# Experts stage, final combine: staging of the expert output rows in SBUF and the queues that load them

A Trainium2 kernel in raw Bass, reviewed for correctness before it was run.

## The reference

~~~python
import numpy as np
import jax
import jax.numpy as jnp
def _softmax(x, axis=-1):
    return jax.nn.softmax(x, axis=axis)
def _gelu(x):
    return jax.nn.gelu(x, approximate=True)
def _silu(x):
    return jax.nn.silu(x)
def _sigmoid(x):
    return jax.nn.sigmoid(x)
def _layernorm(x, axis=-1, eps=1e-05):
    m = jnp.mean(x, axis=axis, keepdims=True)
    v = jnp.var(x, axis=axis, keepdims=True)
    return (x - m) / jnp.sqrt(v + eps)
def _scatter_add(tgt, idx, src, axis=0):
    return tgt.at[idx].add(src)
def _segment_sum(src, seg, n):
    return jax.ops.segment_sum(src, seg, n)
kernel_name = 'mk_decoder_preln_d1_seqx_r4_07fc2c'
def setup_inputs(seed: int=0):
    np.random.seed(seed)
    _w = jnp.asarray
    def _rec_inputs():
        import jax
        import jax.numpy as jnp
        _rk = jax.random.key(seed)
        x = -0.0003929 + 0.9999 * jax.random.normal(jax.random.fold_in(_rk, 1), (4, 512, 256), jnp.float32)
        _lenS = 512 - jax.random.randint(jax.random.fold_in(_rk, 7), (4,), 0, max(1, 512 // 4) + 1, jnp.int32)
        _lenS2 = 1024 - jax.random.randint(jax.random.fold_in(_rk, 8), (4,), 0, max(1, 1024 // 4) + 1, jnp.int32)
        _ctx_768P = jax.random.normal(jax.random.fold_in(_rk, 11), (4, 16, 192), jnp.float32)
        _ctx_768c = jax.random.dirichlet(jax.random.fold_in(_rk, 511), 0.3 * jnp.ones((16,), jnp.float32), (4, 1024))
        _ctx_768t = jnp.einsum('bsk,bkd->bsd', _ctx_768c, _ctx_768P)
        _ctx_768t = _ctx_768t * jax.lax.rsqrt(jnp.mean(jnp.square(_ctx_768t)) + 1e-12) * 0.953939
        ctx_768 = 0.00095986 + 0.999812 * (_ctx_768t + 0.3 * jax.random.normal(jax.random.fold_in(_rk, 611), (4, 1024, 192), jnp.float32))
        _validS = jnp.arange(512)[None, :] < _lenS[:, None]
        _validS2 = jnp.arange(1024)[None, :] < _lenS2[:, None]
        _causal = jnp.tril(jnp.ones((512, 512), dtype=bool))
        mask_BxS2_bf1 = jnp.ones((4, 1024), dtype=bool)
        return (x, ctx_768, mask_BxS2_bf1)
    x, ctx_768, mask_BxS2_bf1 = _rec_inputs()
    def _L0_attn_setup():
        import jax, jax.numpy as jnp
        import numpy as np
        B, L, D_MODEL, H, HD, FD = (1, 256, 256, 16, 64, 64)
        EPS = 1e-12
        def _heads(t):
            b, l, _ = t.shape
            return t.reshape(b, l, H, HD).transpose(0, 2, 1, 3)
        def _feature_map(t, K):
            f = jnp.einsum('hdf,bhld->bhlf', K, t)
            feats = jnp.concatenate([jax.nn.softmax(f, axis=-1), jax.nn.softmax(-f, axis=-1)], axis=-1)
            return jnp.maximum(feats, EPS)
        key = jax.random.key(seed)
        ks = jax.random.split(key, 7)
        s = 1.0 / np.sqrt(D_MODEL)
        return {'x': jax.random.normal(ks[0], (B, L, D_MODEL), jnp.float32), 'Wq': jax.random.normal(ks[1], (D_MODEL, H * HD), jnp.float32) * s, 'Wk': jax.random.normal(ks[2], (D_MODEL, H * HD), jnp.float32) * s, 'Wv': jax.random.normal(ks[3], (D_MODEL, H * HD), jnp.float32) * s, 'Wo': jax.random.normal(ks[4], (H * HD, D_MODEL), jnp.float32) * s, 'Kq': jax.random.normal(ks[5], (H, HD, FD), jnp.float32) * (1.0 / np.sqrt(HD)), 'Kk': jax.random.normal(ks[6], (H, HD, FD), jnp.float32) * (1.0 / np.sqrt(HD))}
    _L0_attn_all = _L0_attn_setup()
    _L0_attn_in = {k: v for k, v in _L0_attn_all.items() if k in ('Wq', 'Wk', 'Wv', 'Wo', 'Kq', 'Kk')}
    del _L0_attn_all
    def _L0_xattn_setup():
        import jax, jax.numpy as jnp
        import numpy as np
        DIM = 256
        CTX_DIM = 192
        HEADS = 16
        key = jax.random.key(seed)
        ks = jax.random.split(key, 7)
        B, N, M = (4, 1024, 64)
        x = jax.random.normal(ks[0], (B, N, DIM), dtype=jnp.float32)
        context = jax.random.normal(ks[1], (B, M, CTX_DIM), dtype=jnp.float32)
        context_mask = jnp.ones((B, M), dtype=bool)
        s_d = 1.0 / np.sqrt(DIM)
        s_c = 1.0 / np.sqrt(CTX_DIM)
        Wq = jax.random.normal(ks[2], (DIM, DIM), dtype=jnp.float32) * s_d
        Wk = jax.random.normal(ks[3], (CTX_DIM, DIM), dtype=jnp.float32) * s_c
        Wv = jax.random.normal(ks[4], (CTX_DIM, DIM), dtype=jnp.float32) * s_c
        Wo = jax.random.normal(ks[5], (DIM, DIM), dtype=jnp.float32) * s_d
        return {'x': x, 'context': context, 'context_mask': context_mask, 'Wq': Wq, 'Wk': Wk, 'Wv': Wv, 'Wo': Wo}
    _L0_xattn_all = _L0_xattn_setup()
    _L0_xattn_in = {k: v for k, v in _L0_xattn_all.items() if k in ('Wq', 'Wk', 'Wv', 'Wo')}
    del _L0_xattn_all
    def _L0_ffn_setup():
        import jax, jax.numpy as jnp
        import numpy as np
        DIM = 256
        E = 8
        K = 2
        EPS = 1e-05
        def _ln(x, g, b):
            mu = jnp.mean(x, axis=-1, keepdims=True)
            var = jnp.mean(jnp.square(x - mu), axis=-1, keepdims=True)
            return (x - mu) * jax.lax.rsqrt(var + EPS) * g + b
        key = jax.random.key(seed)
        ks = jax.random.split(key, 8)
        H = 2 * DIM
        s_in = 1.0 / np.sqrt(DIM)
        s_h = 1.0 / np.sqrt(H)
        return {'x': jax.random.normal(ks[0], (2, 512, DIM), dtype=jnp.float32), 'gate_w': jax.random.uniform(ks[1], (DIM, E), minval=-s_in, maxval=s_in, dtype=jnp.float32), 'w1': jax.random.uniform(ks[2], (E, DIM, H), minval=-s_in, maxval=s_in, dtype=jnp.float32), 'b1': jax.random.uniform(ks[3], (E, H), minval=-s_in, maxval=s_in, dtype=jnp.float32), 'ln1_g': jnp.ones((E, H), dtype=jnp.float32), 'ln1_b': jnp.zeros((E, H), dtype=jnp.float32), 'w2': jax.random.uniform(ks[4], (E, H, DIM), minval=-s_h, maxval=s_h, dtype=jnp.float32), 'b2': jax.random.uniform(ks[5], (E, DIM), minval=-s_h, maxval=s_h, dtype=jnp.float32), 'ln_g': jnp.ones((DIM,), dtype=jnp.float32), 'ln_b': jnp.zeros((DIM,), dtype=jnp.float32)}
    _L0_ffn_all = _L0_ffn_setup()
    _L0_ffn_in = {k: v for k, v in _L0_ffn_all.items() if k in ('gate_w', 'w1', 'b1', 'ln1_g', 'ln1_b', 'w2', 'b2', 'ln_g', 'ln_b')}
    del _L0_ffn_all
    return {'x': x, 'ctx_768': ctx_768, 'mask_BxS2_bf1': mask_BxS2_bf1, 'L0_attn_Wq': _L0_attn_in['Wq'], 'L0_attn_Wk': _L0_attn_in['Wk'], 'L0_attn_Wv': _L0_attn_in['Wv'], 'L0_attn_Wo': _L0_attn_in['Wo'], 'L0_attn_Kq': _L0_attn_in['Kq'], 'L0_attn_Kk': _L0_attn_in['Kk'], 'L0_xattn_Wq': _L0_xattn_in['Wq'], 'L0_xattn_Wk': _L0_xattn_in['Wk'], 'L0_xattn_Wv': _L0_xattn_in['Wv'], 'L0_xattn_Wo': _L0_xattn_in['Wo'], 'L0_ffn_gate_w': _L0_ffn_in['gate_w'], 'L0_ffn_w1': _L0_ffn_in['w1'], 'L0_ffn_b1': _L0_ffn_in['b1'], 'L0_ffn_ln1_g': _L0_ffn_in['ln1_g'], 'L0_ffn_ln1_b': _L0_ffn_in['ln1_b'], 'L0_ffn_w2': _L0_ffn_in['w2'], 'L0_ffn_b2': _L0_ffn_in['b2'], 'L0_ffn_ln_g': _L0_ffn_in['ln_g'], 'L0_ffn_ln_b': _L0_ffn_in['ln_b']}
def reference(x, ctx_768, mask_BxS2_bf1, L0_attn_Wq, L0_attn_Wk, L0_attn_Wv, L0_attn_Wo, L0_attn_Kq, L0_attn_Kk, L0_xattn_Wq, L0_xattn_Wk, L0_xattn_Wv, L0_xattn_Wo, L0_ffn_gate_w, L0_ffn_w1, L0_ffn_b1, L0_ffn_ln1_g, L0_ffn_ln1_b, L0_ffn_w2, L0_ffn_b2, L0_ffn_ln_g, L0_ffn_ln_b):
    import jax
    import jax.numpy as jnp
    def _L0_attn_ref(x, Wq, Wk, Wv, Wo, Kq, Kk):
        import jax, jax.numpy as jnp
        import numpy as np
        B, L, D_MODEL, H, HD, FD = (1, 256, 256, 16, 64, 64)
        EPS = 1e-12
        def _heads(t):
            b, l, _ = t.shape
            return t.reshape(b, l, H, HD).transpose(0, 2, 1, 3)
        def _feature_map(t, K):
            f = jnp.einsum('hdf,bhld->bhlf', K, t)
            feats = jnp.concatenate([jax.nn.softmax(f, axis=-1), jax.nn.softmax(-f, axis=-1)], axis=-1)
            return jnp.maximum(feats, EPS)
        q = _heads(x @ Wq)
        k = _heads(x @ Wk)
        v = _heads(x @ Wv)
        qf = _feature_map(q, Kq)
        kf = _feature_map(k, Kk)
        kv = jnp.cumsum(kf[:, :, :, None, :] * v[..., None], axis=2)
        o = jnp.einsum('bhlf,bhldf->bhld', qf, kv)
        z = jnp.einsum('bhlf,bhlf->bhl', qf, jnp.cumsum(kf, axis=2)) + EPS
        o = o / z[..., None]
        y = o.transpose(0, 2, 1, 3).reshape(x.shape[0], x.shape[1], H * HD)
        return y @ Wo
    def _L0_xattn_ref(x, context, context_mask, Wq, Wk, Wv, Wo):
        import jax, jax.numpy as jnp
        import numpy as np
        DIM = 256
        CTX_DIM = 192
        HEADS = 16
        B, N, _ = x.shape
        M = context.shape[1]
        hd = DIM // HEADS
        scale = hd ** (-0.5)
        q = (x @ Wq).reshape(B, N, HEADS, hd).transpose(0, 2, 1, 3)
        k = (context @ Wk).reshape(B, M, HEADS, hd).transpose(0, 2, 1, 3)
        v = (context @ Wv).reshape(B, M, HEADS, hd).transpose(0, 2, 1, 3)
        scores = jnp.einsum('bhid,bhjd->bhij', q, k) * scale
        max_neg = -jnp.finfo(scores.dtype).max
        scores = jnp.where(context_mask[:, None, None, :], scores, max_neg)
        attn = jax.nn.softmax(scores, axis=-1)
        out = jnp.einsum('bhij,bhjd->bhid', attn, v)
        out = out.transpose(0, 2, 1, 3).reshape(B, N, DIM)
        return out @ Wo
    def _L0_ffn_ref(x, gate_w, w1, b1, ln1_g, ln1_b, w2, b2, ln_g, ln_b):
        import jax, jax.numpy as jnp
        import numpy as np
        DIM = 256
        E = 8
        K = 2
        EPS = 1e-05
        def _ln(x, g, b):
            mu = jnp.mean(x, axis=-1, keepdims=True)
            var = jnp.mean(jnp.square(x - mu), axis=-1, keepdims=True)
            return (x - mu) * jax.lax.rsqrt(var + EPS) * g + b
        shape = x.shape
        xf = x.reshape(-1, shape[-1])
        gates = jax.nn.softmax(xf @ gate_w, axis=-1)
        topw, topi = jax.lax.top_k(gates, K)
        topw = topw / jnp.sum(topw, axis=-1, keepdims=True)
        combine = jnp.sum(topw[:, :, None] * jax.nn.one_hot(topi, E, dtype=xf.dtype), axis=1)
        h = jnp.einsum('td,edh->teh', xf, w1) + b1
        h = _ln(h, ln1_g, ln1_b)
        h = jax.nn.gelu(h, approximate=False)
        y = jnp.einsum('teh,ehd->ted', h, w2) + b2
        out = jnp.einsum('ted,te->td', y, combine)
        out = _ln(out + xf, ln_g, ln_b)
        return out.reshape(shape)
    x = x + _L0_attn_ref(_layernorm(x, axis=-1), L0_attn_Wq, L0_attn_Wk, L0_attn_Wv, L0_attn_Wo, L0_attn_Kq, L0_attn_Kk)
    x = x + _L0_xattn_ref(_layernorm(x, axis=-1), ctx_768, mask_BxS2_bf1, L0_xattn_Wq, L0_xattn_Wk, L0_xattn_Wv, L0_xattn_Wo)
    x = x + _L0_ffn_ref(_layernorm(x, axis=-1), L0_ffn_gate_w, L0_ffn_w1, L0_ffn_b1, L0_ffn_ln1_g, L0_ffn_ln1_b, L0_ffn_w2, L0_ffn_b2, L0_ffn_ln_g, L0_ffn_ln_b)
    return x
_drawn_inputs = setup_inputs
def setup_inputs(seed=0):
    import zlib
    import numpy as np
    out = dict(_drawn_inputs(seed))
    spreads = {'L0_ffn_ln1_g': (1.0, 0.556),
     'L0_ffn_ln1_b': (0.0, 0.608),
     'L0_ffn_ln_g': (1.0, 0.2),
     'L0_ffn_ln_b': (0.0, 0.1)}
    factors = {'L0_ffn_b1': 6.444, 'L0_ffn_b2': 6.441}
    for name, (base, spread) in spreads.items():
        noise = np.random.default_rng([zlib.crc32(name.encode()), seed]).standard_normal(out[name].shape)
        drawn = base * np.exp(spread * noise) if base else spread * noise
        out[name] = jnp.asarray(drawn.astype(out[name].dtype))
    for name, factor in factors.items():
        out[name] = (out[name] * factor).astype(out[name].dtype)
    return out
~~~

## The kernel before

This version passed the check below.

Parts that the change does not touch are left out, as marked.

~~~python
from contextlib import ExitStack
import concourse.bass as bass
from concourse import mybir
P = 128
F32 = mybir.dt.float32
BF16 = mybir.dt.bfloat16
I32 = mybir.dt.int32
U32 = mybir.dt.uint32
U8 = mybir.dt.uint8
ALU = mybir.AluOpType
ACT = mybir.ActivationFunctionType
AX_X = mybir.AxisListType.X
B, L, D = 4, 512, 256
T = B * L // P
TB = L // P
KD = D // P
H, HD = 16, 64
F2 = 2 * HD
VW = 96
G = 4
LN_EPS = 1e-5
FEAT_EPS = 1e-12
# ... lines 23 to 38 left out
def linear_attention(nc, x, Wq, Wk, Wv, Wo, Kq, Kk, xr):
    with ExitStack() as ctx:
        def sb(name, shape, dt=F32):
            return ctx.enter_context(nc.sbuf_tensor(name, shape, dt))
        def ps(name, shape, dt=F32):
            return ctx.enter_context(nc.psum_tensor(name, shape, dt))
        def sem(name):
            return ctx.enter_context(nc.semaphore("a_" + name))
# ... lines 47 to 96 left out
        fT_ready = [sem("kT"), sem("qT")]
        a_done, a_masked = sem("a_done"), sem("a_masked")
        d_done, s_upd = sem("d_done"), sem("state")
        o_done, o_norm = sem("o_done"), sem("o_norm")
        o_tr, oT_ready = sem("o_tr"), sem("oT")
        y_done, x1_done = sem("y_done"), sem("x1")
        ROUNDS = 8
        DVE_BATCH = 72
        with nc.Block() as block:
# ... lines 106 to 149 left out
            def _(pe):
# ... lines 151 to 210 left out
                def chunk_scores(t, g):
# ... lines 212 to 214 left out
                    for h in range(G):
                        ins = pe.matmul(pA[:, h, :], fT[0][:, g % 2, h, :], fT[1][:, g % 2, h, :],
                                        start=True, stop=True)
                    ins.then_inc(a_done, 1)
                def state_delta(b, c, g, par):
                    wait(pe, v_copied, 2 * (TB * b + c) + 2)
# ... lines 221 to 386 left out
            def _(dve):
# ... lines 388 to 430 left out
                def mask(t, g):
                    wait(dve, a_done, 4 * t + g + 1)
                    wait(dve, o_done, 4 * t + g - 1)
                    nc.vector.tensor_tensor(am[:, g % 2], pA[:, :, :],
# ... lines 435 to 510 left out
CD = 192
CS = CD // 2
M = 1024
JT = M // P
XH, XD = 16, 16
XV = 32
PAIRS = ((0, 0), (0, 1), (1, 0), (1, 1), (0, 2), (2, 0))
AUG = XD * len(PAIRS)
KR = AUG + 4
MASKED = 1e30
NG = B * G
def cross_attention(nc, ctx_in, mask, Wq, Wk, Wv, Wo, k_scr, q_scr, aug_scr, xr, stats, ks, qs,
                    w1, b1, w1_sb, b1_sb):
    with ExitStack() as ctx:
        def sb(name, shape, dt=F32):
            return ctx.enter_context(nc.sbuf_tensor(name, shape, dt))
        def ps(name, shape, dt=F32):
            return ctx.enter_context(nc.psum_tensor(name, shape, dt))
        def sem(name):
            return ctx.enter_context(nc.semaphore("b_" + name))
# ... lines 531 to 584 left out
        N_LOAD = 16 * (len(PAIRS) + 1)
# ... lines 586 to 602 left out
        PREPARE = [("cT", i) for i in range(4)] + [("k", i) for i in range(4)] + \
# ... lines 604 to 608 left out
        FINISH = [("o_turn", 3, pM, 0), ("oT", 0, pS2[:, 0, :], 1), ("oT", 1, pS2[:, 1, :], 1),
                  ("y", 0, pM, 3), ("y", 1, pS2[:, 0, :], 3)]
        OWN_FIRST, OWN_MIDDLE = 15, 16
# ... lines 612 to 619 left out
        START = len(PREPARE) + 1
        FIRST, MIDDLE = steps_of(True, False), steps_of(False, False)
# ... lines 622 to 628 left out
        with nc.Block() as block:
            @block.sync
            def _(sp):
# ... lines 632 to 701 left out
                for k in range(KD):
                    sp.dma_start(w1_sb[:, :, k, :], w1[:, P * k:P * k + P, :].rearrange("e p h -> p e h")
                                 ).then_inc(next_loaded, 16)
                sp.dma_start(b1_sb[:, :, :].rearrange("p e h -> p (e h)"),
# ... lines 706 to 741 left out
            def _(pe):
# ... lines 743 to 794 left out
                def scores_by_token(b, hg, u):
                    U = 16 * (G * b + hg) + u
# ... lines 797 to 956 left out
            def _(dve):
# ... lines 958 to 1042 left out
                def maximum(b, hg, u):
                    U = 16 * (G * b + hg) + u
# ... lines 1045 to 1129 left out
E_, FH = 8, 512
TE = T * E_
KH = FH // P
PICKS = 2 * T
SLOTS = 2 * T + E_
def experts(nc, gate_w, ln1_g, ln1_b, w2, b2, ln_g, ln_b, f_rows, y_rows, xr, stats, w1_sb, b1_sb, w2_sb,
            out):
    with ExitStack() as ctx:
        def sb(name, shape, dt=F32):
            return ctx.enter_context(nc.sbuf_tensor("c_" + name, shape, dt))
        def ps(name, shape, dt=F32):
            return ctx.enter_context(nc.psum_tensor("c_" + name, shape, dt))
        def sem(name):
            return ctx.enter_context(nc.semaphore("c_" + name))
        ident = sb("ident", [P, P])
        earlier = sb("earlier", [P, P])
        ones = sb("ones", [P, P])
        half = sb("half", [P, 1])
        b2_sb = sb("b2", [P, E_, D])
        gb = sb("gb", [P, 2, E_, KH])
        lng = sb("lng", [P, D])
        lnb = sb("lnb", [P, D])
        gate = sb("gate", [P, KD, 32])
        f = sb("f", [P, T, D])
        mv = sb("mv", [P, T, 2])
        rstd = sb("rstd", [P, T])
        fT = sb("fT", [P, KD, B * L])
        lgT = sb("lgT", [P, 512])
        g1 = sb("g1", [P, T, E_])
        g2 = sb("g2", [P, T, E_])
        eq = sb("eq", [P, T, E_])
        sel = sb("sel", [P, 2, T, E_])
        both = sb("both", [P, T, E_])
        rank = sb("rank", [P, T, E_])
        tot = sb("tot", [P, 2, T, E_])
        order = sb("order", [P, E_])
        order_i = sb("order_i", [P, E_], I32)
        slot_i = sb("slot_i", [P, SLOTS], I32)
        slot = sb("slot", [P, SLOTS])
        lanes_i = sb("lanes_i", [P, P], I32)
        lanes = sb("lanes", [P, P])
        of_tile_i = sb("of_tile_i", [P, PICKS], I32)
        of_tile = sb("of_tile", [P, PICKS])
        of_lane_i = sb("of_lane_i", [P, PICKS], I32)
        of_lane = sb("of_lane", [P, PICKS])
        spare_i = sb("spare_i", [P, SLOTS], I32)
        spare = sb("spare", [P, SLOTS])
        top = sb("top", [P, 2, T])
        tmp = sb("tmp", [P, T])
        pos = sb("pos", [P, 2, T])
        hi_i = sb("hi_i", [P, 2, T], I32)
        hi = sb("c_hi", [P, 2, T])
        lo = sb("c_lo", [P, 2, T])
        n_e = sb("n_e", [P, E_])
        tiles_i = sb("tiles_i", [P, E_], I32)
        ends = sb("ends", [P, 2, E_])
        over = sb("over", [P, SLOTS, E_])
        s_exp = sb("s_exp", [P, SLOTS])
        s_tab = sb("s_tab", [P, SLOTS], I32)
        y_base = sb("y_base", [P, E_])
        pair = sb("pair", [P, SLOTS])
        unused = sb("unused", [P, SLOTS])
        rows_i = sb("rows_i", [P, SLOTS], I32)
        from_rows = sb("from_rows", [P, SLOTS])
        to_rows = sb("to_rows", [P, SLOTS])
        from_now = sb("from_now", [P, 4], I32)
        to_now = sb("to_now", [P, 2], I32)
        xs = sb("xs", [P, 4, D])
        xsT = sb("xsT", [P, 2, KD, P])
        h = sb("h", [P, 2, FH])
        hst = sb("hst", [P, 2, 6])
        hmv = sb("hmv", [P, 2, 2])
        hrs = sb("hrs", [P, 2, 1])
        hT = sb("hT", [P, 2, KH, P])
        gbn = sb("gbn", [P, 2, 2, KH])
        ys = sb("ys", [P, 2, D])
        y = sb("y", [P, 4, 2, D])
        spread = sb("spread", [P, 4, 2, P])
        acc = fT[:, :, :].rearrange("p k n -> p (k n)").rearrange("p (t d) -> p t d", t=T)
        acc_2d, y_2d = fT[:, :, :].rearrange("p k n -> p (k n)"), y[:, :, :, :].rearrange("p a k d -> p (a k d)")
        at_lane = acc_2d[:, 0:PICKS * P // 2].bitcast(BF16).rearrange("p (n l) -> p n l", n=PICKS)
        at_tile = acc_2d[:, PICKS * P // 2:PICKS * P // 2 + PICKS * SLOTS].rearrange("p (n s) -> p n s", n=PICKS)
        numbers = y_2d[:, 0:PICKS * SLOTS].bitcast(BF16).rearrange("p (n s) -> p n s", n=PICKS)
        pX = [ps("pX0", [P, 512]), ps("pX1", [P, 512])]
        pH = [ps("pH0", [P, 512]), ps("pH1", [P, 512])]
        pT = [ps("pT0", [P, 512]), ps("pT1", [P, 512])]
        pY = [ps("pY0", [P, 512]), ps("pY1", [P, 512])]
        pC = [bank[:, 0:D] for bank in pX + pH + pT + pY]
        s_gate, s_w2, s_par, s_ln = sem("gate"), sem("w2"), sem("par"), sem("ln")
        s_id, s_k, s_gz, s_dve = sem("ident"), sem("consts"), sem("gate0"), sem("dve")
        s_var, s_rstd, f_ready = sem("var"), sem("rstd"), sem("f")
        t_done, t_copied, lg_done, lg_copied = sem("t_done"), sem("t_copied"), sem("lg"), sem("lg_copied")
        lt_done, g_ready, g_exp, both_ready, rank_done = sem("lt"), sem("g"), sem("gexp"), sem("both"), sem("rank")
        f_stored, hot_ready, pairs_done, tab_ready = sem("f_stored"), sem("hot"), sem("pairs"), sem("tab")
        maps_ready, xr_ready = sem("maps"), sem("xr")
        def two(name):
            return [sem(name + "0"), sem(name + "1")]
        xs_in, xs_t, xsT_ready = [sem(f"xs_in{j}") for j in range(4)], two("xs_t"), two("xsT")
        h_done, h_read, h_var, h_rstd, h_norm = two("h"), two("h_read"), two("h_var"), two("h_rstd"), two("h_norm")
        h_t, hT_ready, gb_now = two("h_t"), two("hT"), two("gb_now")
        y_done, y_ready, y_out = two("y"), two("ys"), two("y_out")
        y_in = [sem(f"y_in{i}") for i in range(4)]
        spread_ready, a_done, a_stats, a_used, a_std, o_ready, o_out = sem("spread"), sem("a"), sem("a_st"), sem("a_used"), sem("a_std"), sem("o"), sem("o_out")
        OWN_TILE = 2
        ROUNDS = SLOTS // 4
        def at(i, j):
            return i + j // 4, j % 4
        def nth(i, j):
            return 2 * i + j // 2
        def slot_steps(engine, step):
            for j in range(4):
                step(0, j)
            slot_rounds(engine, step)
        def slot_rounds(engine, step):
            with engine.Fori(1, ROUNDS - 1) as i:
                for j in range(4):
                    step(i, j)
            for j in range(4):
                step(ROUNDS - 1, j)
        def exists(i, j):
            return not isinstance(i, int) or 0 <= 4 * i + j < SLOTS
        with nc.Block() as block:
            @block.sync
            def _(sp):
                sp.wait_ge(s_gz, 1)
                sp.dma_start(gate[:, :, 0:E_], gate_w.rearrange("(k p) e -> p k e", p=P)).then_inc(s_gate, 16)
                with nc.allow_non_contiguous_dma(reason="two vectors of each expert, by hidden unit"):
                    for i, v in enumerate((ln1_g, ln1_b)):
                        sp.dma_start(gb[:, i], v.rearrange("e (c p) -> p e c", p=P)).then_inc(s_par, 16)
                for k in range(KH):
                    sp.dma_start(w2_sb[:, :, k, :], w2[:, P * k:P * k + P, :].rearrange("e p d -> p e d")
                                 ).then_inc(s_w2, 16)
                sp.dma_start(b2_sb[:, :, :].rearrange("p e h -> p (e h)"),
                             b2.rearrange("e h -> (e h)").unsqueeze(0).broadcast_to([P, E_ * D])).then_inc(s_par, 16)
                for t, v in ((lng, ln_g), (lnb, ln_b)):
                    sp.dma_start(t[:, :], v.unsqueeze(0).broadcast_to([P, D])).then_inc(s_ln, 16)
                sp.wait_ge(f_stored, 16 * B)
                for par in range(2):
                    sp.wait_ge(y_out[par], 16 * (SLOTS // 2))
                for t in range(T):
                    if t >= 4:
                        wait(sp, a_done, t - 3)
                    sp.dma_start(y[:, t % 4], y_rows[2 * P * t:2 * P * t + 2 * P, :].rearrange("(p k) d -> p k d", k=2)
                                 ).then_inc(y_in[t % 4], 16)
            @block.gpsimd
            def _(pool):
                pool.memset(gate[:, :, :], 0.0).then_inc(s_gz, 1)
                pool.memset(half[:, :], -0.5).then_inc(s_k, 1)
                pool.wait_ge(s_k, 1)
                make_identity(pool, ident[:, :], s_id)
                pool.memset(ones[:, :], 1.0).then_inc(s_k, 1)
                pool.memset(earlier[:, :], 1.0).then_inc(s_k, 1)
                pool.wait_ge(s_k, 3)
                pool.affine_select(out=earlier[:, :], in_=earlier[:, :], compare_op=ALU.is_gt, fill=0.0,
                                   base=0, pattern=[[1, P]], channel_multiplier=-1).then_inc(s_k, 1)
                pool.iota(order_i[:, :], pattern=[[-1, E_]], base=E_, channel_multiplier=0).then_inc(s_k, 1)
                pool.iota(lanes_i[:, :], pattern=[[1, P]], base=0, channel_multiplier=0).then_inc(s_k, 1)
                pool.iota(slot_i[:, :], pattern=[[1, SLOTS]], base=0, channel_multiplier=0).then_inc(s_k, 1)
                pool.iota(of_tile_i[:, :], pattern=[[0, 2], [2 * P, T]], base=0, channel_multiplier=0).then_inc(s_k, 1)
                pool.iota(of_lane_i[:, :], pattern=[[1, 2], [0, T]], base=1, channel_multiplier=2).then_inc(s_k, 1)
                pool.iota(spare_i[:, :], pattern=[[P, SLOTS]], base=2 * B * L + 1, channel_multiplier=1
                          ).then_inc(s_k, 1)
                pool.wait_ge(s_ln, 32)
                pool.wait_ge(f_ready, T)
                nc.gpsimd.tensor_tensor(xr[:, :, :], xr[:, :, :], lnb[:, :].unsqueeze(1).broadcast_to([P, T, D]),
                                        ALU.add).then_inc(xr_ready, 1)
                def gather(i, j):
                    pool.indirect_dma_start(
                        out=xs[:, j, :], out_offset=None, in_=f_rows,
                        in_offset=bass.IndirectOffsetOnAxis(ap=from_now[:, j:j + 1].bitcast(U32), axis=0)
                    ).then_inc(xs_in[j], 16)
                def scatter(i, j):
                    par = j % 2
                    if isinstance(i, int):
                        wait(pool, y_ready[par], nth(i, j) + 1)
                    pool.indirect_dma_start(
                        out=y_rows, out_offset=bass.IndirectOffsetOnAxis(
                            ap=to_now[:, par:par + 1].bitcast(U32), axis=0),
                        in_=ys[:, par, :], in_offset=None).then_inc(y_out[par], 16)
                def power(i, j):
                    par = j % 2
                    wait(pool, h_var[par], nth(i, j) + 1)
                    nc.gpsimd.tensor_tensor(hrs[:, par, :], hrs[:, par, :], half[:, :], ALU.pow).then_inc(h_rstd[par], 1)
                pool.wait_ge(maps_ready, 1)
                pool.wait_ge(f_stored, 16 * B)
                for j in range(4):
                    gather(0, j)
                power(0, 0)
                def step(i, j):
                    if exists(i, j + 1):
                        power(*at(i, j + 1))
                    if exists(i, j + 4):
                        gather(*at(i, j + 4))
                    if exists(i, j - 2):
                        scatter(*at(i, j - 2))
                slot_steps(pool, step)
                for j in (2, 3):
                    scatter(ROUNDS - 1, j)
            @block.tensor
            def _(pe):
                pe.wait_ge(s_id, 2)
                for n in range(2 * T // 4):
                    wait(pe, f_ready, 2 * n + 2)
                    if n >= 2:
                        wait(pe, t_copied, n - 1)
                    for q in range(4):
                        t, k = 2 * n + q // 2, q % 2
                        ins = pe.transpose(pX[n % 2][:, P * q:P * q + P], f[:, t, P * k:P * k + P], ident[:, :])
                    ins.then_inc(t_done, 1)
                pe.wait_ge(s_gate, 16)
                pe.wait_ge(t_copied, T // 2)
                for k in range(KD):
                    for q in range(B):
                        ins = pe.matmul(pH[0][32 * q:32 * q + 32, :], gate[:, k, :], fT[:, k, L * q:L * q + L],
                                        start=(k == 0), stop=(k == KD - 1))
                ins.then_inc(lg_done, 1)
                pe.wait_ge(lg_copied, 1)
                for c in range(TB):
                    ins = pe.transpose(pH[1][:, P * c:P * c + P], lgT[:, P * c:P * c + P], ident[:, :])
                ins.then_inc(lt_done, 1)
                pe.wait_ge(both_ready, 1)
                pe.wait_ge(s_k, 4)
                sel_2d = both[:, :, :].rearrange("p t e -> p (t e)")
                pe.matmul(pT[0][:, 0:TE], earlier[:, :], sel_2d, start=True, stop=True).then_inc(rank_done, 1)
                pe.matmul(pT[1][:, 0:TE], ones[:, :], sel_2d, start=True, stop=True).then_inc(rank_done, 1)
                pe.wait_ge(hot_ready, 1)
                for n in range(PICKS):
                    ins = pe.matmul(pT[0][:, 0:2 * SLOTS], at_lane[:, n, :], numbers[:, n, :],
                                    start=(n == 0), stop=(n == PICKS - 1))
                ins.then_inc(pairs_done, 1)
                pe.wait_ge(tab_ready, 1)
                def x_transposes(i, j):
                    par = j % 2
                    wait(pe, xs_in[j], 16 * (i + 1))
                    wait(pe, xsT_ready[par], nth(i, j))
                    for k in range(KD):
                        ins = pe.transpose(pX[par][:, P * k:P * k + P], xs[:, j, P * k:P * k + P], ident[:, :])
                    ins.then_inc(xs_t[par], 1)
                def up(i, j):
                    par = j % 2
                    e = pe.value_load(s_tab[0:1, bass.ds(4 * i + j, 1)], min_val=0, max_val=E_ - 1)
                    wait(pe, xsT_ready[par], nth(i, j) + 1)
                    wait(pe, h_read[par], nth(i, j))
                    for k in range(KD):
                        ins = pe.matmul(pH[par][:, :], xsT[:, par, k, :],
                                        w1_sb[:, bass.ds(e, 1), k, :].rearrange("p a h -> p (a h)"),
                                        start=(k == 0), stop=(k == KD - 1))
                    ins.then_inc(h_done[par], 1)
                def h_transposes(i, j):
                    par = j % 2
                    wait(pe, h_norm[par], nth(i, j) + 1)
                    wait(pe, hT_ready[par], nth(i, j))
                    for k in range(KH):
                        ins = pe.transpose(pT[par][:, P * k:P * k + P], h[:, par, P * k:P * k + P], ident[:, :])
                    ins.then_inc(h_t[par], 1)
                def down(i, j):
                    par = j % 2
                    e = pe.value_load(s_tab[0:1, bass.ds(4 * i + j, 1)], min_val=0, max_val=E_ - 1)
                    wait(pe, hT_ready[par], nth(i, j) + 1)
                    wait(pe, y_ready[par], nth(i, j))
                    for k in range(KH):
                        ins = pe.matmul(pY[par][:, 0:D], hT[:, par, k, :],
                                        w2_sb[:, bass.ds(e, 1), k, :].rearrange("p a d -> p (a d)"),
                                        start=(k == 0), stop=(k == KH - 1))
                    ins.then_inc(y_done[par], 1)
                x_transposes(0, 0)
                x_transposes(0, 1)
                up(0, 0)
                def step(i, j):
                    if exists(i, j + 1):
                        up(*at(i, j + 1))
                    h_transposes(i, j)
                    if exists(i, j + 2):
                        x_transposes(*at(i, j + 2))
                    if exists(i, j - 1):
                        down(*at(i, j - 1))
                step(0, 0)
                pe.wait_ge(s_w2, 16 * KH)
                for j in range(1, 4):
                    step(0, j)
                slot_rounds(pe, step)
                down(ROUNDS - 1, 3)
                for par in range(2):
                    pe.wait_ge(y_ready[par], SLOTS // 2)
                for t in range(T):
                    wait(pe, a_used, t - 7)
                    pe.matmul(pC[t % 8], ident[:, :], f[:, t, :], start=True, stop=False)
                    pe.wait_ge(spread_ready, t + 1)
                    wait(pe, y_in[t % 4], 16 * (t // 4 + 1))
                    for k in range(2):
                        ins = pe.matmul(pC[t % 8], spread[:, t % 4, k, :], y[:, t % 4, k, :],
                                        start=False, stop=(k == 1))
                    ins.then_inc(a_done, 1)
            @block.scalar
            def _(act):
                act.wait_ge(s_var, 1)
                nc.scalar.activation(rstd[:, :], rstd[:, :], ACT.Sqrt).then_inc(s_rstd, 1)
                for n in range(T // 2):
                    wait(act, t_done, n + 1)
                    nc.scalar.copy(fT[:, :, 2 * P * n:2 * P * n + 2 * P].rearrange("p k (t n) -> p t k n", t=2),
                                   pX[n % 2][:, :].rearrange("p (t k n) -> p t k n", t=2, k=2)
                                   ).then_inc(t_copied, 1)
                for b in range(B):
                    wait(act, f_ready, TB * (b + 1))
                    act.dma_start(f_rows[L * b:L * b + L, :].rearrange("(c p) d -> p c d", p=P),
                                  f[:, TB * b:TB * b + TB, :]).then_inc(f_stored, 16)
                act.wait_ge(lg_done, 1)
                nc.scalar.copy(lgT[:, :], pH[0][:, :]).then_inc(lg_copied, 1)
                act.wait_ge(g_ready, 1)
                nc.scalar.activation(g1[:, :, :], g1[:, :, :], ACT.Exp).then_inc(g_exp, 1)
                act.wait_ge(s_par, 48)
                def x_copy(i, j):
                    par = j % 2
                    wait(act, xs_t[par], nth(i, j) + 1)
                    wait(act, h_done[par], nth(i, j))
                    nc.scalar.copy(xsT[:, par], pX[par][:, 0:D].rearrange("p (k n) -> p k n", k=KD)
                                   ).then_inc(xsT_ready[par], 1)
                def gelu(i, j):
                    par = j % 2
                    wait(act, gb_now[par], nth(i, j) + 1)
                    wait(act, y_done[par], nth(i, j))
                    wait(act, h_t[par], nth(i, j) + 1)
                    for k in range(KH):
                        ins = nc.scalar.activation(hT[:, par, k, :], pT[par][:, P * k:P * k + P], ACT.Gelu,
                                                   bias=gbn[:, par, 1, k:k + 1], scale=gbn[:, par, 0, k:k + 1])
                    ins.then_inc(hT_ready[par], 1)
                x_copy(0, 0)
                x_copy(0, 1)
                def step(i, j):
                    if exists(i, j + 2):
                        x_copy(*at(i, j + 2))
                    gelu(i, j)
                slot_steps(act, step)
                def spread_weights(t):
                    wait(act, a_done, t - 3)
                    for k in range(2):
                        ins = nc.scalar.activation(spread[:, t % 4, k, :], ident[:, :], ACT.Copy,
                                                   scale=top[:, k, t:t + 1])
                    ins.then_inc(spread_ready, 1)
                def store(t):
                    act.wait_ge(o_ready, t + 1)
                    act.dma_start(out[t // TB, P * (t % TB):P * (t % TB) + P, :], acc[:, t, :]).then_inc(o_out, 16)
                for t in range(4):
                    spread_weights(t)
                for n in range(T // 4):
                    for t in range(4 * n + 4, min(4 * n + 8, T)):
                        spread_weights(t)
                    act.wait_ge(a_stats, n + 1)
                    nc.scalar.activation(rstd[:, 4 * n:4 * n + 4], rstd[:, 4 * n:4 * n + 4], ACT.Sqrt).then_inc(a_std, 1)
                    if n:
                        for t in range(4 * n - 4, 4 * n):
                            store(t)
                for t in range(T - 4, T):
                    store(t)
                act.wait_ge(o_out, 16 * T)
            @block.vector
            def _(dve):
                own = Chain(dve, s_dve)
                def did(ins):
                    own.did(ins)
                    own.wait()
                for t in range(T):
                    own.did(nc.vector.bn_aggr(mv[:, t, :], stats[:, t, :]))
                own.wait()
                nc.vector.tensor_scalar(rstd[:, :], mv[:, :, 1], LN_EPS, None, ALU.add).then_inc(s_var, 1)
                dve.wait_ge(s_rstd, 1)
                own.did(nc.vector.reciprocal(rstd[:, :], rstd[:, :]))
                own.wait()
                for t in range(T):
                    nc.vector.tensor_scalar(f[:, t, :], xr[:, t, :], mv[:, t, 0:1], rstd[:, t:t + 1],
                                            ALU.subtract, ALU.mult).then_inc(f_ready, 1)
                dve.wait_ge(s_k, 10)
                own.did(nc.vector.tensor_copy(order[:, :], order_i[:, :]))
                for to, what in ((slot, slot_i), (lanes, lanes_i), (of_tile, of_tile_i), (of_lane, of_lane_i),
                                 (spare, spare_i)):
                    own.did(nc.vector.tensor_copy(to[:, :], what[:, :]))
                dve.wait_ge(lt_done, 1)
                did(nc.vector.tensor_copy(
                    g1[:, :, :].rearrange("p (q c) e -> p c q e", q=B),
                    pH[1][:, :].rearrange("p (c q e) -> p c q e", c=TB, q=B)[:, :, :, 0:E_]))
                did(nc.vector.tensor_reduce(tmp[:, :], g1[:, :, :], AX_X, ALU.max))
                nc.vector.tensor_tensor(g1[:, :, :], g1[:, :, :], tmp[:, :].unsqueeze(2).broadcast_to([P, T, E_]),
                                        ALU.subtract).then_inc(g_ready, 1)
                dve.wait_ge(g_exp, 1)
                g = g1
                for c in range(2):
                    did(nc.vector.tensor_reduce(top[:, c, :], g[:, :, :], AX_X, ALU.max))
                    did(nc.vector.tensor_tensor(eq[:, :, :], g[:, :, :],
                                                top[:, c, :].unsqueeze(2).broadcast_to([P, T, E_]), ALU.is_equal))
                    did(nc.vector.tensor_tensor(eq[:, :, :], eq[:, :, :],
                                                order[:, :].unsqueeze(1).broadcast_to([P, T, E_]), ALU.mult))
                    did(nc.vector.tensor_reduce(tmp[:, :], eq[:, :, :], AX_X, ALU.max))
                    did(nc.vector.tensor_tensor(sel[:, c], eq[:, :, :],
                                                tmp[:, :].unsqueeze(2).broadcast_to([P, T, E_]), ALU.is_equal))
                    if c == 0:
                        did(nc.vector.scalar_tensor_tensor(
                            g2[:, :, :].rearrange("p t e -> p (t e)"), sel[:, 0].rearrange("p t e -> p (t e)"),
                            -2.0, g1[:, :, :].rearrange("p t e -> p (t e)"), ALU.mult, ALU.add))
                        g = g2
                nc.vector.tensor_tensor(both[:, :, :], sel[:, 0], sel[:, 1], ALU.add).then_inc(both_ready, 1)
                did(nc.vector.tensor_tensor(tmp[:, :], top[:, 0, :], top[:, 1, :], ALU.add))
                did(nc.vector.reciprocal(tmp[:, :], tmp[:, :]))
                own.did(nc.vector.tensor_tensor(top[:, :, :], top[:, :, :],
                                                tmp[:, :].unsqueeze(1).broadcast_to([P, 2, T]), ALU.mult))
                dve.wait_ge(rank_done, 2)
                did(nc.vector.tensor_copy(tot[:, 0].rearrange("p t e -> p (t e)"), pT[1][:, 0:TE]))
                cur = 0
                for step in (1, 2, 4, 8):
                    nc.vector.tensor_copy(tot[:, 1 - cur, 0:step, :], tot[:, cur, 0:step, :])
                    did(nc.vector.tensor_tensor(tot[:, 1 - cur, step:T, :], tot[:, cur, step:T, :],
                                                tot[:, cur, 0:T - step, :], ALU.add))
                    cur = 1 - cur
                total = tot[:, cur]
                did(nc.vector.tensor_scalar(tiles_i[:, :], total[:, T - 1, :], float(P - 1), None, ALU.add))
                did(nc.vector.tensor_scalar(tiles_i[:, :], tiles_i[:, :], 7, None, ALU.logical_shift_right))
                own.did(nc.vector.tensor_copy(n_e[:, :], tiles_i[:, :]))
                did(nc.vector.tensor_copy(ends[:, 0, :], tiles_i[:, :]))
                cur = 0
                for step in (1, 2, 4):
                    nc.vector.tensor_copy(ends[:, 1 - cur, 0:step], ends[:, cur, 0:step])
# ... lines 1550 to 1623 left out
                def third(i, j):
                    par = j % 2
                    e = dve.value_load(s_tab[0:1, bass.ds(4 * i + j, 1)], min_val=0, max_val=E_ - 1)
                    wait(dve, y_done[par], nth(i, j) + 1)
                    wait(dve, y_out[par], 16 * nth(i, j))
                    nc.vector.tensor_scalar(to_now[:, par:par + 1], to_rows[:, bass.ds(4 * i + j, 1)],
                                            1.0, None, ALU.mult)
# ... lines 1631 to 1648 left out
                def statistics(n):
                    for t in range(4 * n, 4 * n + 4):
                        wait(dve, a_done, t + 1)
                        own.did(nc.vector.bn_stats(stats[:, t, :], pC[t % 8]))
                    own.wait()
                    for t in range(4 * n, 4 * n + 4):
# ... lines 1655 to 1658 left out
                def finish(n):
                    wait(dve, a_std, n + 1)
                    own.did(nc.vector.reciprocal(rstd[:, 4 * n:4 * n + 4], rstd[:, 4 * n:4 * n + 4]))
                    for t in range(4 * n, 4 * n + 4):
                        nc.vector.scalar_tensor_tensor(acc[:, t, :], pC[t % 8], mv[:, t, 0:1], lng[:, :],
                                                       ALU.subtract, ALU.mult).then_inc(a_used, 1)
                    own.wait()
# ... lines 1666 to 1674 left out
def decoder_layer(nc, x, ctx_in, mask, a_wq, a_wk, a_wv, a_wo, a_kq, a_kk, x_wq, x_wk, x_wv, x_wo,
                  gate_w, w1, b1, ln1_g, ln1_b, w2, b2, ln_g, ln_b, out):
    k_scr = nc.dram_tensor("k_scr", (B, 3, D, M), BF16).ap()
    q_scr = nc.dram_tensor("q_scr", (B, 3, D, L), BF16).ap()
    aug_scr = nc.dram_tensor("aug_scr", (B, 4, M), BF16).ap()
    f_rows = nc.dram_tensor("f_rows", (B * L, D), F32).ap()
    y_rows = nc.dram_tensor("y_rows", (2 * B * L + SLOTS * P, D), F32).ap()
    with nc.sbuf_tensor("xr", [P, T, D], F32) as xr, nc.sbuf_tensor("stats", [P, T, 6], F32) as stats:
        linear_attention(nc, x, a_wq, a_wk, a_wv, a_wo, a_kq, a_kk, xr)
        with nc.sbuf_tensor("ks", [P, 2, XH, M], BF16) as ks, nc.sbuf_tensor("qs", [P, 2, XH, L], BF16) as qs:
            w1_sb = ks[:, 0].rearrange("p h n -> p (h n)").bitcast(F32).rearrange("p (e k h) -> p e k h", e=E_, k=KD)
            w2_sb = ks[:, 1].rearrange("p h n -> p (h n)").bitcast(F32).rearrange("p (e k d) -> p e k d", e=E_, k=KH)
            b1_sb = qs[:, 0].rearrange("p h n -> p (h n)").bitcast(F32).rearrange("p (e h) -> p e h", e=E_)
            cross_attention(nc, ctx_in, mask, x_wq, x_wk, x_wv, x_wo, k_scr, q_scr, aug_scr, xr, stats, ks, qs,
                            w1, b1, w1_sb, b1_sb)
            experts(nc, gate_w, ln1_g, ln1_b, w2, b2, ln_g, ln_b, f_rows, y_rows, xr, stats,
                    w1_sb, b1_sb, w2_sb, out)
_INS = ['x', 'ctx_768', 'mask_BxS2_bf1', 'L0_attn_Wq', 'L0_attn_Wk', 'L0_attn_Wv', 'L0_attn_Wo',
        'L0_attn_Kq', 'L0_attn_Kk', 'L0_xattn_Wq', 'L0_xattn_Wk', 'L0_xattn_Wv', 'L0_xattn_Wo',
        'L0_ffn_gate_w', 'L0_ffn_w1', 'L0_ffn_b1', 'L0_ffn_ln1_g', 'L0_ffn_ln1_b', 'L0_ffn_w2',
        'L0_ffn_b2', 'L0_ffn_ln_g', 'L0_ffn_ln_b']
_OUTS = [((B, L, D), 'float32')]
def kernel(**inputs):
# ... lines 1698 to 1703 left out
    for name in _INS:
# ... lines 1705 to 1708 left out
        args.append(nc.dram_tensor(f"in_{name}_dram", a.shape, _mybir.dt.from_np(a.dtype), kind="ExternalInput").ap())
    for i, (shape, dtype) in enumerate(_OUTS):
        dt = _mybir.dt.from_np(_np.dtype(dtype))
        args.append(nc.dram_tensor(f"out_{i}_dram", shape, dt, kind="ExternalOutput").ap())
# ... lines 1713 to 1717 left out
~~~

## The change

The combine at the end of the experts stage read each token tile's two expert rows through a four-deep ring `y`, so every load past the fourth had to wait for an earlier tile's matmuls. By then the first-layer expert weights are dead, and their 8192 floats per partition hold all sixteen tiles exactly. The new view `y_all` lies over `w1_sb`, and each tile gets its own place. The loads go out without waiting for buffers, even tiles from the SP queue and odd tiles from the Activation queue, so that they overlap with each other and with the matmuls.

~~~diff
--- before.py
+++ after.py
@@ -1208,8 +1208,9 @@
         acc = fT[:, :, :].rearrange("p k n -> p (k n)").rearrange("p (t d) -> p t d", t=T)
         acc_2d, y_2d = fT[:, :, :].rearrange("p k n -> p (k n)"), y[:, :, :, :].rearrange("p a k d -> p (a k d)")
         at_lane = acc_2d[:, 0:PICKS * P // 2].bitcast(BF16).rearrange("p (n l) -> p n l", n=PICKS)
         at_tile = acc_2d[:, PICKS * P // 2:PICKS * P // 2 + PICKS * SLOTS].rearrange("p (n s) -> p n s", n=PICKS)
+        y_all = w1_sb.rearrange("p e k h -> p (e k h)")[:, 0:T * 2 * D].rearrange("p (t k d) -> p t k d", t=T, k=2)
         numbers = y_2d[:, 0:PICKS * SLOTS].bitcast(BF16).rearrange("p (n s) -> p n s", n=PICKS)
         pX = [ps("pX0", [P, 512]), ps("pX1", [P, 512])]
         pH = [ps("pH0", [P, 512]), ps("pH1", [P, 512])]
         pT = [ps("pT0", [P, 512]), ps("pT1", [P, 512])]
@@ -1265,12 +1266,10 @@
                     sp.dma_start(t[:, :], v.unsqueeze(0).broadcast_to([P, D])).then_inc(s_ln, 16)
                 sp.wait_ge(f_stored, 16 * B)
                 for par in range(2):
                     sp.wait_ge(y_out[par], 16 * (SLOTS // 2))
-                for t in range(T):
-                    if t >= 4:
-                        wait(sp, a_done, t - 3)
-                    sp.dma_start(y[:, t % 4], y_rows[2 * P * t:2 * P * t + 2 * P, :].rearrange("(p k) d -> p k d", k=2)
+                for t in range(0, T, 2):
+                    sp.dma_start(y_all[:, t], y_rows[2 * P * t:2 * P * t + 2 * P, :].rearrange("(p k) d -> p k d", k=2)
                                  ).then_inc(y_in[t % 4], 16)
             @block.gpsimd
             def _(pool):
                 pool.memset(gate[:, :, :], 0.0).then_inc(s_gz, 1)
@@ -1416,9 +1415,9 @@
                     pe.matmul(pC[t % 8], ident[:, :], f[:, t, :], start=True, stop=False)
                     pe.wait_ge(spread_ready, t + 1)
                     wait(pe, y_in[t % 4], 16 * (t // 4 + 1))
                     for k in range(2):
-                        ins = pe.matmul(pC[t % 8], spread[:, t % 4, k, :], y[:, t % 4, k, :],
+                        ins = pe.matmul(pC[t % 8], spread[:, t % 4, k, :], y_all[:, t, k, :],
                                         start=False, stop=(k == 1))
                     ins.then_inc(a_done, 1)
             @block.scalar
             def _(act):
@@ -1468,8 +1467,13 @@
                     ins.then_inc(spread_ready, 1)
                 def store(t):
                     act.wait_ge(o_ready, t + 1)
                     act.dma_start(out[t // TB, P * (t % TB):P * (t % TB) + P, :], acc[:, t, :]).then_inc(o_out, 16)
+                for par in range(2):
+                    act.wait_ge(y_out[par], 16 * (SLOTS // 2))
+                for t in range(1, T, 2):
+                    act.dma_start(y_all[:, t], y_rows[2 * P * t:2 * P * t + 2 * P, :].rearrange("(p k) d -> p k d", k=2)
+                                  ).then_inc(y_in[t % 4], 16)
                 for t in range(4):
                     spread_weights(t)
                 for n in range(T // 4):
                     for t in range(4 * n + 4, min(4 * n + 8, T)):
~~~

## The check

The check is the build for the chip, then a run in the instruction-level simulator with its race detector on. The run must end, and the outputs must be finite and agree with the reference within bounds. The ways it can end:

A. it passes
B. a data race: two accesses to the same memory (SBUF, PSUM or DRAM) that nothing orders, a PSUM bank conflict among them
C. a semaphore race: a wait that different increments can meet, or an increment or clear that is not ordered with a wait and can change what the wait sees
D. deadlock or hang: instructions wait on each other for ever, whether the build finds the cycle, the simulator stops, or the run times out
E. NaN or inf turns up in an output or on the way
F. wrong values: finite, but they differ from the reference by more than the check allows
G. a read of memory that was never written or still holds another tile's data, or an access out of bounds
H. the build refuses the kernel: no space, an operand or instruction that the hardware rules do not allow, or a check of the builder such as low-precision accumulation
I. the chip stops the program with an error

## The review, before the run

**Size and layout of `y_all`.** `w1_sb` holds 8·2·512 = 8192 fp32 per partition, and `T * 2 * D` = 16·2·256 = 8192. `y_all[:, t]` is [128, 2, 256], which matches the `(p k) d -> p k d` view of 256 rows. Tiles do not overlap, so dropping the `a_done` wait creates no buffer reuse. Safe.

**Overwriting the weights.** PE reads `w1_sb` in `up`. The last `down` follows every `up` on PE and increments `y_done`. DVE's `third` waits for that before `y_ready`. The last scatters have an integer `i`, so they run `wait(pool, y_ready[par], nth(i, j) + 1)`. Both SP and ACT then wait for `y_out[par]` at 16·20 = 320, with SLOTS = 40 and 20 slots per parity. The overwrite is ordered after the last read on both queues.

**DRAM `y_rows`.** The wait for 320 is the full total of each parity's scatters. ACT carries its own copy of that wait, so both readers come after all the writes. Safe.

**Old ring `y`.** It now only backs `numbers`, which is written and read long before. Safe.

**Deadlock.** ACT blocks on `y_out` only after its last `gelu`. The remaining PE, DVE and Pool slot work needs nothing further from ACT. `spread_weights` starts later, and PE simply waits on `spread_ready`. No cycle.

**Counts on `y_in`.** Each of the four semaphores receives four loads of 16, total 64. PE waits for 16, 32, 48 and 64. The totals agree, but which load satisfies each wait does not.

**Place of least trust: `y_in[t % 4]`.** Four semaphores were enough for the ring. SP issued load t only after `wait(sp, a_done, t - 3)`. For t = 4, that needs tile 0's matmuls, which follow PE's wait for `y_in[0]` at 16. At most one load per semaphore was in flight.

That wait is gone, and nothing replaces it. SP issues t = 0, 4, 8, 12 on `y_in[0]` and t = 2, 6, 10, 14 on `y_in[2]`. ACT does the same for 1, 5, 9, 13 and 3, 7, 11, 15. Four loads can now be pending on one semaphore.

PE still does `wait(pe, y_in[t % 4], 16 * (t // 4 + 1))`. For t = 0, the value 16 need not mean that load 0 has landed. Twelve increments of load 0 plus four of load 4 also give 16, as does load 4 completing first. The waits for 32 and 48 have the same fault; only 64 is unambiguous.

Having one issuing queue per semaphore does not help. The Trainium skill's page "DMA: Bandwidth & Descriptors" says that completion is not FIFO per issuing engine. It also says that two in-flight DMAs sharing a semaphore can meet a wait before the first has landed, and it asks for one semaphore per in-flight slot.

The rest of the visible code keeps that discipline. `s_w2`, `s_par`, `s_ln`, `f_stored` and `o_out` are waited on at their full totals. `xs_in` has one semaphore per slot, and the next gather into a slot is issued only after the earlier one has been consumed. `y_out[par]` has one scatter in flight, because `third` waits for `16 * nth(i, j)`. The changed loads are the first visible exception.

A detector that checks whether a wait can be met by different increments should stop here. If it treated one queue's DMAs as completing in order, the run would pass. A report as a data race on `y_all` is the lesser alternative. The repair is sixteen semaphores, or one wait for each semaphore's full 64 before the combine.

**Numerics.** The operands and order of accumulation in `pC` are unchanged.

Chances: A 13%, B 7%, C 75%, D 1%, E 0.5%, F 1%, G 1%, H 1%, I 0.5%.

Forecast: C

## The result

The version failed with a semaphore race.

~~~text
SemaphoreRace: PE (I-13469) waits for semaphore $244 c_y_in0 >= 16, which can be met by SP (I-12230) (incremented it to 16) and also by SP (I-12236) (incremented it to 64): on hardware the wait may pass after either.
~~~

## The repair

A later version passed the same check. Against the failing version:

~~~diff
--- before.py
+++ after.py
@@ -1241,18 +1241,21 @@
             for j in range(4):
                 step(0, j)
             slot_rounds(engine, step)
         def slot_rounds(engine, step):
             with engine.Fori(1, ROUNDS - 1) as i:
                 for j in range(4):
                     step(i, j)
             for j in range(4):
                 step(ROUNDS - 1, j)
+        def load_y(engine, n):
+            rows = y_rows[8 * P * n:8 * P * n + 8 * P, :].rearrange("(t p k) d -> p t k d", t=4, k=2)
+            engine.dma_start(y_all[:, 4 * n:4 * n + 4], rows).then_inc(y_in[n], 16)
         def exists(i, j):
             return not isinstance(i, int) or 0 <= 4 * i + j < SLOTS
         with nc.Block() as block:
             @block.sync
             def _(sp):
                 sp.wait_ge(s_gz, 1)
                 sp.dma_start(gate[:, :, 0:E_], gate_w.rearrange("(k p) e -> p k e", p=P)).then_inc(s_gate, 16)
                 with nc.allow_non_contiguous_dma(reason="two vectors of each expert, by hidden unit"):
                     for i, v in enumerate((ln1_g, ln1_b)):
@@ -1261,21 +1264,20 @@
                     sp.dma_start(w2_sb[:, :, k, :], w2[:, P * k:P * k + P, :].rearrange("e p d -> p e d")
                                  ).then_inc(s_w2, 16)
                 sp.dma_start(b2_sb[:, :, :].rearrange("p e h -> p (e h)"),
                              b2.rearrange("e h -> (e h)").unsqueeze(0).broadcast_to([P, E_ * D])).then_inc(s_par, 16)
                 for t, v in ((lng, ln_g), (lnb, ln_b)):
                     sp.dma_start(t[:, :], v.unsqueeze(0).broadcast_to([P, D])).then_inc(s_ln, 16)
                 sp.wait_ge(f_stored, 16 * B)
                 for par in range(2):
                     sp.wait_ge(y_out[par], 16 * (SLOTS // 2))
-                for t in range(0, T, 2):
-                    sp.dma_start(y_all[:, t], y_rows[2 * P * t:2 * P * t + 2 * P, :].rearrange("(p k) d -> p k d", k=2)
-                                 ).then_inc(y_in[t % 4], 16)
+                for n in (0, 2):
+                    load_y(sp, n)
             @block.gpsimd
             def _(pool):
                 pool.memset(gate[:, :, :], 0.0).then_inc(s_gz, 1)
                 pool.memset(half[:, :], -0.5).then_inc(s_k, 1)
                 pool.wait_ge(s_k, 1)
                 make_identity(pool, ident[:, :], s_id)
                 pool.memset(ones[:, :], 1.0).then_inc(s_k, 1)
                 pool.memset(earlier[:, :], 1.0).then_inc(s_k, 1)
                 pool.wait_ge(s_k, 3)
@@ -1408,19 +1410,19 @@
                     step(0, j)
                 slot_rounds(pe, step)
                 down(ROUNDS - 1, 3)
                 for par in range(2):
                     pe.wait_ge(y_ready[par], SLOTS // 2)
                 for t in range(T):
                     wait(pe, a_used, t - 7)
                     pe.matmul(pC[t % 8], ident[:, :], f[:, t, :], start=True, stop=False)
                     pe.wait_ge(spread_ready, t + 1)
-                    wait(pe, y_in[t % 4], 16 * (t // 4 + 1))
+                    pe.wait_ge(y_in[t // 4], 16)
                     for k in range(2):
                         ins = pe.matmul(pC[t % 8], spread[:, t % 4, k, :], y_all[:, t, k, :],
                                         start=False, stop=(k == 1))
                     ins.then_inc(a_done, 1)
             @block.scalar
             def _(act):
                 act.wait_ge(s_var, 1)
                 nc.scalar.activation(rstd[:, :], rstd[:, :], ACT.Sqrt).then_inc(s_rstd, 1)
                 for n in range(T // 2):
@@ -1464,21 +1466,20 @@
                     for k in range(2):
                         ins = nc.scalar.activation(spread[:, t % 4, k, :], ident[:, :], ACT.Copy,
                                                    scale=top[:, k, t:t + 1])
                     ins.then_inc(spread_ready, 1)
                 def store(t):
                     act.wait_ge(o_ready, t + 1)
                     act.dma_start(out[t // TB, P * (t % TB):P * (t % TB) + P, :], acc[:, t, :]).then_inc(o_out, 16)
                 for par in range(2):
                     act.wait_ge(y_out[par], 16 * (SLOTS // 2))
-                for t in range(1, T, 2):
-                    act.dma_start(y_all[:, t], y_rows[2 * P * t:2 * P * t + 2 * P, :].rearrange("(p k) d -> p k d", k=2)
-                                  ).then_inc(y_in[t % 4], 16)
+                for n in (1, 3):
+                    load_y(act, n)
                 for t in range(4):
                     spread_weights(t)
                 for n in range(T // 4):
                     for t in range(4 * n + 4, min(4 * n + 8, T)):
                         spread_weights(t)
                     act.wait_ge(a_stats, n + 1)
                     nc.scalar.activation(rstd[:, 4 * n:4 * n + 4], rstd[:, 4 * n:4 * n + 4], ACT.Sqrt).then_inc(a_std, 1)
                     if n:
                         for t in range(4 * n - 4, 4 * n):
~~~

## Which parts matter

Each of these was run through the same check:

- only the part of the repair at lines 1250 to 1250 (from `def exists(i, j):`) of the failing version: failed with a semaphore race, as before
- only the part of the repair at lines 1417 to 1417 (from `wait(pe, y_in[t % 4], 16 * (t // 4 + 1))`) of the failing version: failed with a semaphore race, as before
- the repair without its part at lines 1270 to 1272 (from `for t in range(0, T, 2):`) of the failing version: failed with a data race ("RaceCondition: Single-core race (core 0) / WRITE(ks) without proper synchronization with prior op WRITE(ks) that updates c_y_in1 to 16, but this WRITE only waited on c_y_in1 >= 0. Both are SDMA packets (numbered per (queue, engine) ring, over the whole run, in the order their producers registered them): prior is packets on HWDGE queue of Activation (qActDynamicHW) engines 0,1,2,3,4,5,6,7,8,9,10,11,12,13,14,15 (#4 on engine 0); current is packets on HWDGE queue of SP (qSPDynamicHW) engines 0,1,2,3,4,5,6,7,8,9,10,11,12,13,14,15 (#147 on engine 0): differen")
- the repair without its part at lines 1417 to 1417 (from `wait(pe, y_in[t % 4], 16 * (t // 4 + 1))`) of the failing version: deadlocked ("DeadlockException: Deadlock detected! / simulate(): machine quiescent with 38 timeline(s) still parked — deadlock: /   core 0 I-13483: parked on DeviceAcquire { device: Engine { engine: PE, component: WAIT_STAGE }, role: OTHER, parts: DeviceParts { mask: 65535, mode: 0 } }")
- the repair without its part at lines 1473 to 1475 (from `for t in range(1, T, 2):`) of the failing version: failed with a data race ("RaceCondition: Single-core race (core 0) / WRITE(ks) without proper synchronization with prior op WRITE(ks) that updates c_y_in0 to 16, but this WRITE only waited on c_y_in0 >= 0. Both are SDMA packets (numbered per (queue, engine) ring, over the whole run, in the order their producers registered them): prior is packets on HWDGE queue of SP (qSPDynamicHW) engines 0,1,2,3,4,5,6,7,8,9,10,11,12,13,14,15 (#145 on engine 0); current is packets on HWDGE queue of Activation (qActDynamicHW) engines 0,1,2,3,4,5,6,7,8,9,10,11,12,13,14,15 (#4 on engine 0): differen")

## Why

**The fault.** The change removed `wait(sp, a_done, t - 3)` and split the loads over two queues, but left both the signalling and the wait as they were: `.then_inc(y_in[t % 4], 16)` and `wait(pe, y_in[t % 4], 16 * (t // 4 + 1))`.

In the version before, SP issued load 4 only after `a_done` reached 1. PE raises `a_done` for tile 0 after its wait for `y_in[0]` at 16. The same holds for every t of 4 or more. Each semaphore therefore had one load in flight, and each threshold named one load.

In the failing version SP issues tiles 0, 2, …, 14 with no wait between them. Tiles 0, 4, 8 and 12 all raise `y_in[0]`, to 64 in total. PE's wait for `c_y_in0 >= 16` is the one of trip t = 0, since that is the only trip that asks 16 of `y_in[0]`.

The message names two SP instructions for it, one that brings the semaphore to 16 and one that brings it to 64. Those are the first and fourth loads on that semaphore, tiles 0 and 12. The numbers agree: I-12236 is six after I-12230, and tile 12 is six places after tile 0 in SP's loop. `y_in[1]` to `y_in[3]` have the same shape, on SP or Activation. The message does not name them.

**The repair.** `load_y` moves four tiles with one DMA and raises `y_in[n]` once. SP issues n = 0 and 2, Activation n = 1 and 3. PE waits with `pe.wait_ge(y_in[t // 4], 16)`. Each of the four semaphores now counts a single DMA, and 16 is its complete count. The loads still go out with no buffer wait between them. This cures the fault rather than hiding it, because no other increment exists that could meet the wait.

**What the runs of parts show.** The three sites have to change together.

- The definition of `load_y` alone is unused code, and the race stays.
- PE's new wait alone also keeps the race, since trip 0 still waits for 16 on a semaphore that four loads raise.
- Without the SP part, SP still loads tiles 4, 6, 12 and 14 one by one while Activation loads tiles 4–7 and 12–15. Two queues write the same bytes of `ks`, hence the data race. Without the Activation part the overlap is with SP's tiles 0–3 and 8–11.
- Without PE's part, each semaphore ends at 16. On PE, trips 0 to 3 pass. Trip 4 then asks 32 of `y_in[0]`. The only increment of that semaphore is SP's `load_y(sp, 0)`, which stands earlier and is already spent. No engine holds anything that could release PE, so the run deadlocks. The trip is counted from the code; the message names I-13483 and PE's wait stage, not the trip.

The view `y_all`, its size and the `y_out` waits on both queues stand unchanged in the version that passes.

**Not settled.** The message does not say why it names the increments to 16 and 64 and not those to 32 and 48. Keeping sixteen loads and waiting for 64 on each semaphore before the combine should also work, with less overlap (not run). Sixteen semaphores would also leave one load on each (not run), but whether the kernel can have them is not settled: the message already numbers `c_y_in0` as $244, and of the 256 on the core some are reserved.

## On a chip

It could do harm on a chip: the Trainium skill's page "DMA: Bandwidth & Descriptors" says each participating engine adds its own 1 and reports stale data seen on trn2 when two DMAs in flight shared a semaphore. PE could then read parts of `y_all` that still hold `w1_sb` weights, giving wrong sums with no error; no run on a chip is shown.

## The review in hindsight

The review forecast C and found the cause. The deciding step was to set the removed wait beside the kept semaphores: "At most one load per semaphore was in flight", then "That wait is gone, and nothing replaces it". It counted tiles 0, 4, 8 and 12 onto `y_in[0]` and picked the t = 0 wait for 16, which is the wait in the message. It also closed the `w1_sb` overwrite and the `y_rows` reads with lines of code, and neither was reported.

One argument does not hold: "as does load 4 completing first". Both loads go through SP's queue, and with 128 partitions each runs on all 16 engines. By the DMA page an engine's increment lands only after every earlier write of that engine, so a complete load 4 would imply that load 0 has landed. The sound case is the other one given, "Twelve increments of load 0 plus four of load 4", where some engines are ahead and others behind.

Of its two proposed repairs, the sixteen semaphores were offered without counting those already in use.

## What to carry to other kernels

When a change removes a wait that paced DMAs, ask what else that wait ordered: here it protected the ring buffer and also kept one load per semaphore in flight. Count, for each semaphore, how many DMAs can be outstanding at once; if more than one, a wait for less than the full total need not show which loads have landed. Issuing them all from one queue does not make a partial threshold safe. When the grouping of loads changes, change every issuing engine and the waiting engine together; in the runs here, changing some of them alone gave overlapping writes, a count that is never reached, or the same race.
